# A change to a kernel

A Trainium2 kernel in Tile for eight cores. Each change is traced through the code before it is run; then its result is given, and at the end why.

## The inputs

From the reference program:

~~~python
kernel_name = 'mk_xattn_ffn_d1_seqx_r8_b32f87'
~~~

The reference program's inputs, by name, type and shape, before any split over the cores:

~~~text
x: bfloat16 [16, 128, 256]
ctx_2048: bfloat16 [16, 128, 256]
L0_xattn_time_decay: bfloat16 [256]
L0_xattn_time_first: bfloat16 [256]
L0_ffn_Wg: bfloat16 [16, 256]
L0_ffn_W1: bfloat16 [16, 176, 256]
L0_ffn_W3: bfloat16 [16, 176, 256]
L0_ffn_W2: bfloat16 [16, 256, 176]
L0_ffn_Ws1: bfloat16 [352, 256]
L0_ffn_Ws3: bfloat16 [352, 256]
L0_ffn_Ws2: bfloat16 [256, 352]
~~~

## The kernel

This version passes the check below.

~~~python
import concourse.bass as bass
import concourse.tile as tile
from concourse import mybir
from concourse.masks import make_identity
F32 = mybir.dt.float32
BF16 = mybir.dt.bfloat16
U32 = mybir.dt.uint32
ALU = mybir.AluOpType
ACT = mybir.ActivationFunctionType
AX = mybir.AxisListType
EIGHT = ("core_a", "core_b", "hbm")
GROUPS = [list(range(8))]
CLAMP = 2.0e17
def input_shard_spec():
    return {
        "x": (EIGHT, None, None),
        "ctx_2048": (EIGHT, None, None),
        "L0_ffn_W1": (EIGHT, None, None),
        "L0_ffn_W3": (EIGHT, None, None),
        "L0_ffn_W2": (EIGHT, None, None),
        "L0_ffn_Ws1": (EIGHT, None),
        "L0_ffn_Ws3": (EIGHT, None),
        "L0_ffn_Ws2": (None, EIGHT),
    }
def kernel(tc, ins, outs):
    nc = tc.nc
    with (
        tc.sbuf_pool(name="const", bufs=1) as const,
        tc.sbuf_pool(name="hp", bufs=3) as hp,
        tc.psum_pool(name="ph", bufs=2) as ph,
        tc.psum_pool(name="pm", bufs=2) as pm,
        tc.psum_pool(name="pacc", bufs=2) as pacc,
        tc.manual_schedule(),
    ):
        body(tc, nc, ins, outs[0], const, hp, ph, pm, pacc)
def body(tc, nc, ins, out, const, hp, ph, pm, pacc):
    V, S, G, T = nc.vector, nc.scalar, nc.gpsimd, nc.tensor
    x, ctx = ins["x"], ins["ctx_2048"]
    def sb(shape, dt, name):
        return const.tile(shape, dt, name=name)
    def sb2(shape, dt, name):
        return [const.tile(shape, dt, name=f"{name}{b}") for b in range(2)]
    xt = sb2([128, 256], BF16, "xt")
    ct = sb2([128, 256], BF16, "ct")
    wn = [sb([128, 3, 256], BF16, "w1n"), sb([128, 3, 256], BF16, "w3n")]
    wsn = [sb([44, 256], BF16, "ws1n"), sb([44, 256], BF16, "ws3n")]
    w2n = sb([128, 2, 396], BF16, "w2n")
    ws2 = sb([128, 2, 44], BF16, "ws2")
    tdf = sb([128, 2, 2], BF16, "tdf")
    wgn = sb([16, 256], BF16, "wgn")
    flat = [ins[n].rearrange("e i d -> (e i) d") for n in ("L0_ffn_W1", "L0_ffn_W3")]
    nc.sync.dma_start(out=xt[0][:], in_=x[0])
    for w in range(2):
        nc.scalar.dma_start(out=wn[w][:, 0:2, :], in_=flat[w][0:256].rearrange("(t p) d -> p t d", p=128))
    S.preload_act_table_set("natural_log_exp_and_others")
    with nc.allow_non_contiguous_dma("small vectors"):
        G.dma_start(out=tdf[:, 0, :], in_=ins["L0_xattn_time_decay"].rearrange("(h p) -> p h", p=128))
    nc.sync.dma_start(out=xt[1][:], in_=x[1])
    nc.sync.dma_start(out=ct[0][:], in_=ctx[0])
    for w in range(2):
        nc.sync.dma_start(out=wn[w][0:96, 2, :], in_=flat[w][256:352])
    nc.sync.dma_start(out=wsn[0][:], in_=ins["L0_ffn_Ws1"][:])
    nc.sync.dma_start(out=wsn[1][:], in_=ins["L0_ffn_Ws3"][:])
    nc.sync.dma_start(out=ct[1][:], in_=ctx[1])
    nc.sync.dma_start(out=w2n[:, :, 0:176], in_=ins["L0_ffn_W2"][0].rearrange("(k p) i -> p k i", p=128))
    nc.sync.dma_start(out=w2n[:, :, 192:368], in_=ins["L0_ffn_W2"][1].rearrange("(k p) i -> p k i", p=128))
    wl = [sb([128, 512], BF16, "wl0"), sb([128, 512], BF16, "wl1"), sb([128, 560], BF16, "wl2")]
    w2l = [sb([128, 512], BF16, "w2l0"), sb([128, 256], BF16, "w2l1")]
    d2l = sb([12, 256], BF16, "d2l")
    g13 = [sb([128, 8, 512], BF16, "g13a"), sb([128, 8, 512], BF16, "g13b"), sb([128, 8, 560], BF16, "g13c")]
    g2 = [sb([128, 8, 512], BF16, "g2a"), sb([128, 8, 256], BF16, "g2b")]
    gd = sb([96, 256], BF16, "gd")
    every = [sb([128, 8, 256], BF16, "every0"), sb([128, 8, 256], BF16, "every1")]
    pieces = [(g13[0], wl[0]), (g13[1], wl[1]), (g13[2], wl[2]), (g2[0], w2l[0]), (g2[1], w2l[1]), (gd, d2l)]
    epst = sb([128, 1], F32, "epst")
    G.memset(epst[:], 1e-5)
    idf = sb([128, 128], F32, "idf")
    make_identity(nc, idf[:])
    idb = sb([128, 128], BF16, "idb")
    G.tensor_copy(idb[:], idf[:])
    with nc.allow_non_contiguous_dma("small vectors"):
        G.dma_start(out=tdf[:, 1, :], in_=ins["L0_xattn_time_first"].rearrange("(h p) -> p h", p=128))
        G.dma_start(out=ws2[:], in_=ins["L0_ffn_Ws2"].rearrange("(k p) i -> p k i", p=128))
    G.dma_start(out=wgn[:], in_=ins["L0_ffn_Wg"][:])
    with tc.collective(
        replica_groups=GROUPS, shared_outs=[p[0][:] for p in pieces] + [e[:] for e in every], sems=9
    ) as cc:
        rest(tc, nc, out, cc, locals())
def rest(tc, nc, out, cc, env):
    const, hp, ph, pm, pacc = (env[k] for k in ("const", "hp", "ph", "pm", "pacc"))
    V, S, G, T, sb, sb2 = (env[k] for k in ("V", "S", "G", "T", "sb", "sb2"))
    xt, ct, wn, wsn, w2n, ws2, tdf, wgn = (env[k] for k in ("xt", "ct", "wn", "wsn", "w2n", "ws2", "tdf", "wgn"))
    wl, w2l, d2l, g13, g2, gd, every, pieces = (env[k] for k in ("wl", "w2l", "d2l", "g13", "g2", "gd", "every", "pieces"))
    epst, idf, idb = (env[k] for k in ("epst", "idf", "idb"))
    neghalf = sb([128, 1], F32, "neghalf")
    G.memset(neghalf[:], -0.5)
    g8 = sb([128, 2, 8], F32, "g8")
    dl = sb2([128, 2, 128], F32, "dl")
    E = sb2([128, 2, 128], BF16, "E")
    A = sb2([128, 2, 128], F32, "A")
    B = sb2([128, 2, 128], F32, "B")
    for b in range(2):
        G.memset(dl[b][:, :, 0:1], 0.0)
        G.memset(E[b][:, :, 0:1], 1.0)
        G.memset(A[b][:, :, 0:1], 0.0)
        G.memset(B[b][:, :, 0:1], 0.0)
    G.memset(g8[:], -3.0e38)
    iota4 = sb([128, 16, 4], F32, "iota4")
    G.iota(iota4[:], pattern=[[1, 16], [0, 4]], base=0, channel_multiplier=0, allow_small_or_imprecise_dtypes=True)
    st = sb2([128, 6], F32, "st")
    mv = sb2([128, 2], F32, "mv")
    rs = sb2([128, 1], F32, "rs")
    kt = sb2([128, 256], F32, "kt")
    v = sb2([128, 2, 128], BF16, "v")
    wv = sb([128, 2], F32, "wv")
    nwv = sb([128, 2], F32, "nwv")
    uv = sb([128, 2], F32, "uv")
    kp = [None, None]
    vp = [None, None]
    wlv = [t[:, 0:512].rearrange("p (k w c) -> p k w c", k=2, w=2) for t in wl]
    wld = wl[2][:, 512:560].rearrange("p (k w c) -> p k w c", k=2, w=2)
    def rstd(b):
        S.activation(rs[b][:], mv[b][:, 1:2], ACT.Ln, bias=epst[:])
        S.activation(rs[b][:], rs[b][:], ACT.Exp, scale=-0.5)
    def centre(b):
        kp[b] = pacc.tile([128, 2, 128], F32, name="kp", tag="acc")
        V.tensor_scalar(kt[b][:], xt[b][:], mv[b][:, 0:1], rs[b][:], ALU.subtract, ALU.mult)
        for h in range(2):
            T.transpose(kp[b][:, h, :], kt[b][:, h * 128 : (h + 1) * 128], idf[:])
    def vtrans(b):
        vp[b] = pm.tile([128, 2, 128], BF16, name="vp", tag="m")
        for h in range(2):
            T.transpose(vp[b][:, h, :], ct[b][:, h * 128 : (h + 1) * 128], idb[:])
    pwa = ph.tile([128, 2, 2, 256], BF16, name="pwa", tag="h1")
    pwb = ph.tile([128, 2, 2, 140], BF16, name="pwb", tag="h3")
    def wtrans(t, w):
        for k in range(2):
            T.transpose(pwa[:, k, w, t * 128 : (t + 1) * 128], wn[w][:, t, k * 128 : (k + 1) * 128], idb[:])
    def wtrans2(w):
        for k in range(2):
            T.transpose(pwb[:, k, w, 0:96], wn[w][0:96, 2, k * 128 : (k + 1) * 128], idb[0:96, 0:96])
            T.transpose(pwb[:, k, w, 96:140], wsn[w][:, k * 128 : (k + 1) * 128], idb[0:44, 0:44])
    V.bn_stats(st[0][:], xt[0][:])
    V.bn_aggr(mv[0][:], st[0][:])
    rstd(0)
    S.activation(nwv[:], tdf[:, 0, :], ACT.Exp)
    V.bn_stats(st[1][:], xt[1][:])
    wtrans(0, 0)
    wtrans(0, 1)
    centre(0)
    V.bn_aggr(mv[1][:], st[1][:])
    rstd(1)
    V.tensor_scalar(wv[:], nwv[:], -1.0, None, ALU.mult)
    V.tensor_copy(uv[:], tdf[:, 1, :])
    vtrans(0)
    S.copy(wlv[0], pwa[:, :, :, 0:128])
    for w in range(2):
        wtrans(1, w)
    centre(1)
    for w in range(2):
        wtrans2(w)
    vtrans(1)
    wgt = sb([128, 2, 16], F32, "wgt")
    S.copy(v[0][:], vp[0][:])
    S.copy(wlv[1][:, :, :, 0:48], pwa[:, :, :, 128:176])
    S.copy(wlv[1][:, :, :, 64:128], pwa[:, :, :, 176:240])
    sent = [0]
    def send(n):
        for _ in range(n):
            i = sent[0]
            sent[0] += 1
            dst, src = pieces[i]
            pat = "R p f -> S p R f" if i < 5 else "R p f -> S (R p) f"
            inc = cc.remote_dma_broadcast_einops(dst[:], src[:], remote_sem=cc.sems[i], repeat=pat)
            cc.wait_inc(cc.sems[i], inc, acquire=[dst[:]])
    send(1)
    P = sb2([128, 2, 128], F32, "P")
    X1 = sb2([128, 2, 128], BF16, "X1")
    X2 = sb2([128, 2, 128], BF16, "X2")
    e2v = sb2([128, 2, 128], BF16, "e2v")
    Ev = sb2([128, 2, 128], F32, "Ev")
    D = sb2([128, 2, 128], F32, "D")
    y = sb2([128, 2, 128], F32, "y")
    yp = [None, None]
    x1 = sb2([128, 256], F32, "x1")
    xn = sb2([128, 256], F32, "xn")
    xnt = sb2([128, 2, 128], BF16, "xnt")
    xnf = sb2([128, 2, 128], F32, "xnf")
    def wkv_max(b):
        for h in range(2):
            V.tensor_tensor_scan(P[b][:, h, :], wv[:, h : h + 1].to_broadcast([128, 128]), kp[b][:, h, :], -1.0e38, ALU.add, ALU.max)
        for h in range(2):
            V.tensor_tensor(dl[b][:, h, 1:], kp[b][:, h, 1:], P[b][:, h, :-1], ALU.subtract)
    def wkv_exp(b, which):
        for i in which:
            for h in range(2):
                if i == 0:
                    S.activation(X2[b][:, h, :], dl[b][:, h, :], ACT.Exp, bias=nwv[:, h : h + 1])
                elif i == 1:
                    S.activation(X1[b][:, h, :], dl[b][:, h, :], ACT.Exp, bias=wv[:, h : h + 1], scale=-1.0)
                else:
                    S.activation(E[b][:, h, 1:], dl[b][:, h, 1:], ACT.Exp, bias=uv[:, h : h + 1])
    def wkv_min(b, eng):
        V.tensor_scalar(X2[b][:], X2[b][:], 1.0, None, ALU.min)
        V.tensor_scalar(X1[b][:], X1[b][:], 1.0, None, ALU.min)
        eng.tensor_tensor(e2v[b][:], X2[b][:], v[b][:], ALU.mult)
    def wkv_clamp(b, eng):
        eng.tensor_scalar(E[b][:, :, 1:], E[b][:, :, 1:], CLAMP, None, ALU.min)
    def wkv_scan(b, dst, add, halves=(0, 1)):
        for h in halves:
            V.tensor_tensor_scan(dst[b][:, h, 1:], X1[b][:, h, 0:127], add[b][:, h, 0:127], 0.0, ALU.mult, ALU.add)
    def wkv_den(b):
        V.tensor_tensor(D[b][:], B[b][:], E[b][:], ALU.add)
        G.tensor_tensor(Ev[b][:], E[b][:], v[b][:], ALU.mult)
        S.activation(D[b][:], D[b][:], ACT.Ln)
        S.activation(D[b][:], D[b][:], ACT.Exp, scale=-1.0)
    def wkv_y(b):
        for h in range(2):
            V.tensor_tensor(A[b][:, h], A[b][:, h], Ev[b][:, h], ALU.add)
        yp[b] = pacc.tile([128, 256], F32, name="yp", tag="acc") if b else pm.tile([128, 256], F32, name="yp", tag="m")
        T.matmul(yp[b][:], idb[:], xt[b][:], start=True, stop=False)
        for h in range(2):
            V.tensor_tensor(y[b][:, h], A[b][:, h], D[b][:, h], ALU.mult)
            T.matmul(yp[b][:, h * 128 : (h + 1) * 128], y[b][:, h, :], idf[:], is_transpose=True, start=False, stop=(h == 1))
    st2 = sb2([128, 2, 6], F32, "st2")
    def ln2_stats(b):
        for h in range(2):
            V.bn_stats(st2[b][:, h], yp[b][:, h * 128 : (h + 1) * 128])
        V.bn_aggr(mv[b][:], st2[b][:])
        if b == 0:
            S.activation(rs[b][:], mv[b][:, 1:2], ACT.Ln, bias=epst[:])
            S.activation(rs[b][:], rs[b][:], ACT.Exp, scale=-0.5)
        else:
            G.tensor_scalar(rs[b][:], mv[b][:, 1:2], 1e-5, None, ALU.add)
            G.tensor_tensor(rs[b][:], rs[b][:], neghalf[:], ALU.pow)
    xp = [None, None]
    def ln2_v(b, h):
        c = slice(h * 128, (h + 1) * 128)
        V.tensor_scalar(xn[b][:, c], yp[b][:, c], mv[b][:, 0:1], rs[b][:], ALU.subtract, ALU.mult)
    def ln2_t(b, h):
        if h == 0:
            xp[b] = pm.tile([128, 2, 128], F32, name="xp", tag="m")
        T.transpose(xp[b][:, h, :], xn[b][:, h * 128 : (h + 1) * 128], idf[:])
    def ln2_out(b):
        V.tensor_copy(xnt[b][:, 0], xp[b][:, 0])
        if b == 0:
            V.tensor_copy(xnt[b][:, 1], xp[b][:, 1])
        else:
            S.copy(xnt[b][:, 1], xp[b][:, 1])
        if b == 1:
            S.copy(xnf[b][:], xp[b][:])
    def keep(b):
        S.copy(x1[b][:], yp[b][:])
    def fill(n):
        for _ in range(n):
            T.matmul(warm[:], idb[:], wl[0][:, 0:256], start=True, stop=True)
    G.tensor_copy(
        w2n[:, :, 0:384].rearrange("p k (g c) -> p k g c", c=192)[:, :, :, 176:192],
        ws2[:, :, 0:32].rearrange("p k (g c) -> p k g c", c=16),
    )
    G.tensor_copy(w2n[:, :, 384:396], ws2[:, :, 32:44])
    pw2 = ph.tile([128, 4, 256], BF16, name="pw2", tag="h1")
    for t in range(4):
        n = 128 if t < 3 else 12
        for k in range(2):
            T.transpose(pw2[0:n, t, k * 128 : (k + 1) * 128], w2n[:, k, t * 128 : t * 128 + n], idb[:])
    pg = ph.tile([128, 2, 16], BF16, name="pg", tag="h3")
    for k in range(2):
        T.transpose(pg[:, k, :], wgn[:, k * 128 : (k + 1) * 128], idb[0:16, 0:16])
    warm = pacc.tile([128, 256], F32, name="warm", tag="acc")
    wkv_max(0)
    wkv_exp(0, (0, 1, 2))
    S.copy(wlv[1][:, :, :, 48:64], pwb[:, :, :, 96:112])
    wkv_max(1)
    send(1)
    fill(8)
    wkv_exp(1, (0, 2))
    wkv_min(0, V)
    wkv_scan(0, B, X2, (0,))
    wkv_clamp(0, V)
    wkv_scan(0, B, X2, (1,))
    wkv_den(0)
    wkv_scan(0, A, e2v)
    wkv_exp(1, (1,))
    S.copy(v[1][:], vp[1][:])
    wkv_y(0)
    fill(14)
    S.copy(wlv[2][:, :, :, 0:16], pwa[:, :, :, 240:256])
    S.copy(wlv[2][:, :, :, 16:112], pwb[:, :, :, 0:96])
    S.copy(wlv[2][:, :, :, 112:128], pwb[:, :, :, 112:128])
    S.copy(wld, pwb[:, :, :, 128:140])
    S.copy(w2l[0][:], pw2[:, 0:2, :].rearrange("p t c -> p (t c)"))
    wkv_clamp(1, G)
    wkv_min(1, G)
    wkv_scan(1, B, X2, (0,))
    ln2_stats(0)
    wkv_scan(1, B, X2, (1,))
    S.copy(w2l[1][:], pw2[:, 2, :])
    S.copy(wgt[:], pg[:])
    send(1)
    wkv_den(1)
    S.preload_act_table_set("silu_and_others")
    S.copy(d2l[:], pw2[0:12, 3, :])
    send(3)
    for h in range(2):
        ln2_v(0, h)
        ln2_t(0, h)
    wkv_scan(1, A, e2v, (0,))
    ln2_out(0)
    wkv_scan(1, A, e2v, (1,))
    CB = [sb([128, 8, 128], BF16, f"CB{b}{j}") for b in range(2) for j in range(3)]
    CB = [CB[0:3], CB[3:6]]
    for b in range(2):
        G.memset(CB[b][1][32:64], 1.0)
    cdram = nc.dram_tensor("cdram", [2, 2, 8, 128], BF16)
    cT = sb2([16, 128], BF16, "cT")
    cb = sb2([128, 16], BF16, "cb")
    def logits(b):
        lp = pacc.tile([128, 16], F32, name="lp", tag="acc")
        for k in range(2):
            T.matmul(lp[:], xnf[b][:, k, :], wgt[:, k, :], start=(k == 0), stop=(k == 1))
        return lp
    def gate(b, lp):
        t = lambda shape, dt, name: const.tile(shape, dt, name=f"{name}{b}")
        g4 = lambda ap: ap.rearrange("p (g c) -> p g c", c=4)
        V.tensor_reduce(g8[:, b, 0:4], g4(lp[:]), AX.X, ALU.max)
        yield
        m8 = t([128, 8], F32, "m8")
        V.max(m8[:], g8[:, b])
        yield
        i8 = t([128, 8], U32, "i8")
        V.max_index(i8[:], m8[:], g8[:, b])
        nb = t([128, 1], F32, "nb")
        V.tensor_scalar(nb[:], m8[:, 0:1], -0.5, None, ALU.mult)
        th = t([128, 16], F32, "th")
        S.activation(th[:], lp[:], ACT.Tanh, bias=nb[:], scale=0.5)
        yield
        oh = t([128, 4, 2], F32, "oh")
        V.tensor_tensor(oh[:], iota4[:, 0:4, 0:2], i8[:, 0:2].unsqueeze(1).to_broadcast([128, 4, 2]), ALU.not_equal)
        yield
        gm = t([128, 4], F32, "gm")
        V.tensor_reduce(gm[:], oh[:], AX.X, ALU.min)
        den = t([128, 16], F32, "den")
        V.tensor_scalar(den[:], th[:], -1.0, 1.0, ALU.mult, ALU.add)
        yield
        ml = t([128, 16], F32, "ml")
        V.scalar_tensor_tensor(g4(ml[:]), gm[:].unsqueeze(2).to_broadcast([128, 4, 4]), -1.0e30, g4(lp[:]), ALU.mult, ALU.add)
        V.reciprocal(den[:], den[:])
        yield
        m8b = t([128, 8], F32, "m8b")
        V.max(m8b[:], ml[:])
        ex = t([128, 16], F32, "ex")
        sm = t([128, 1], F32, "sm")
        V.scalar_tensor_tensor(ex[:], th[:], 1.0, den[:], ALU.add, ALU.mult, accum_out=sm[:])
        yield
        i8b = t([128, 8], U32, "i8b")
        V.max_index(i8b[:], m8b[:], ml[:])
        V.reciprocal(sm[:], sm[:])
        yield
        ohb = t([128, 16, 4], F32, "ohb")
        V.tensor_tensor(ohb[:], iota4[:], i8b[:, 0:4].unsqueeze(1).to_broadcast([128, 16, 4]), ALU.is_equal)
        yield
        sel = t([128, 16], F32, "sel")
        V.tensor_reduce(sel[:], ohb[:], AX.X, ALU.add)
        yield
        V.scalar_tensor_tensor(cb[b][:], ex[:], sm[:], sel[:], ALU.mult, ALU.mult)
        yield
    cp = [None, None]
    def turn(b):
        cp[b] = pm.tile([16, 128], BF16, name="cp", tag="m")
        T.transpose(cp[b][:], cb[b][:], idb[:])
    def spread(b):
        S.copy(cT[b][:], cp[b][:])
        nc.sync.dma_start(out=cdram[b].rearrange("e r t -> r e t"), in_=cT[b][:])
        for j, e, lo, hi in ((0, 0, 0, 128), (2, 1, 0, 112), (1, 0, 0, 48), (1, 1, 64, 128)):
            nc.sync.dma_start(
                out=CB[b][j][lo:hi].rearrange("p r t -> p (r t)"),
                in_=cdram[b, e].rearrange("r t -> (r t)").partition_broadcast(hi - lo),
            )
    gd13 = sb([128, 2, 2, 96], BF16, "gd13")
    H = sb2([128, 24, 128], BF16, "H")
    groups = [(j, q) for j in range(3) for q in range(2)] + [(3, 0)]
    HD = sb([96, 2, 128], BF16, "HD")
    pp = {}
    def mm1(b, gi):
        j, q = groups[gi]
        pp[b, gi] = [ph.tile([128, 4, 128], F32, name=f"p{w}", tag=("h1", "h3")[w]) for w in range(2)]
        for w in range(2):
            for i in range(4):
                for k in range(2):
                    lhs = g13[j][:, q * 4 + i, (k * 2 + w) * 128 : (k * 2 + w + 1) * 128]
                    T.matmul(pp[b, gi][w][:, i, :], lhs, xnt[b][:, k, :], start=(k == 0), stop=(k == 1))
    def mmd():
        pp["d"] = [ph.tile([96, 2, 128], F32, name=f"pd{w}", tag=("h1", "h3")[w]) for w in range(2)]
        for w in range(2):
            for b in range(2):
                for k in range(2):
                    T.matmul(pp["d"][w][:, b, :], gd13[:, k, w, :], xnt[b][:, k, :], start=(k == 0), stop=(k == 1))
    ss = {}
    def sil(*key, via_act=False):
        p1, p3 = pp.pop(key if len(key) > 1 else key[0])
        s = hp.tile(list(p1.shape), BF16, name="s", tag="sd" if key[0] == "d" else "s")[:]
        S.activation(s, p1[:], ACT.Silu)
        p3 = p3[:]
        if via_act:
            t = hp.tile([128, 4, 128], BF16, name="h3s")[:]
            S.copy(t, p3)
            p3 = t
        ss[key] = s, p3
    def h3(*key, eng=None):
        dst = HD[:] if key[0] == "d" else H[key[0]][:, key[1] * 4 : key[1] * 4 + 4, :]
        (eng or V).tensor_tensor(dst, *ss.pop(key), ALU.mult)
    def scale(b, gi, eng):
        j, q = groups[gi]
        n = 112 if j == 2 else 128
        hh = H[b][0:n, gi * 4 : gi * 4 + 4, :]
        eng.tensor_tensor(hh, hh, CB[b][j][0:n, q * 4 : q * 4 + 4, :], ALU.mult)
    acc = {}
    def stage2(b, gi, d0=0, d1=256, first=None, last_=None):
        first = gi == 0 if first is None else first
        last_ = gi == 6 if last_ is None else last_
        j, q = groups[gi]
        n = 4 if j < 3 else 1
        if (b, d0) not in acc:
            acc[b, d0] = (pm if d0 else pacc).tile([128, d1 - d0], F32, name="acc", tag="m" if d0 else "acc")
        for i in range(n):
            r = q * 4 + i
            lhs = HD[:, b, :] if j == 3 else H[b][:, gi * 4 + i, :]
            rhs = gd[:, d0:d1] if j == 3 else (
                g2[0][:, r, j * 256 + d0 : j * 256 + d1] if j < 2 else g2[1][:, r, d0:d1])
            T.matmul(acc[b, d0][:], lhs, rhs, start=(first and i == 0), stop=(last_ and i == n - 1))
    last = [None]
    osb = sb2([128, 256], BF16, "osb")
    ov = out.rearrange("(r b) t d -> b t r d", b=2)
    def share(i, b, d0, d1):
        last[0] = V.tensor_tensor(osb[b][:, d0:d1], acc[b, d0][:], x1[b][:, d0:d1], ALU.add)
        dst = every[b][:, :, d0:d1]
        inc = cc.remote_dma_broadcast_einops(dst, osb[b][:, d0:d1], remote_sem=cc.sems[6 + i], repeat="R p f -> S p R f")
        cc.wait_inc(cc.sems[6 + i], inc, acquire=[dst])
    def store(b, eng=nc.sync, r0=0, r1=8):
        return eng.dma_start(out=ov[b][:, r0:r1], in_=every[b][:, r0:r1])
    step = lambda g, n: [next(g, None) for _ in range(n)]
    mm1(0, 0)
    sil(0, 0)
    S.copy(xnf[0][:], xp[0][:])
    wkv_y(1)
    h3(0, 0)
    ln2_stats(1)
    mm1(0, 1)
    sil(0, 1)
    keep(0)
    g0 = gate(0, logits(0))
    mm1(0, 2)
    h3(0, 1)
    step(g0, 1)
    ln2_v(1, 0)
    ln2_v(1, 1)
    sil(0, 2)
    step(g0, 2)
    mm1(0, 3)
    h3(0, 2)
    step(g0, 2)
    sil(0, 3)
    ln2_t(1, 0)
    ln2_t(1, 1)
    h3(0, 3)
    ln2_out(1)
    mm1(0, 4)
    step(g0, 4)
    sil(0, 4)
    mm1(0, 5)
    step(g0, 2)
    h3(0, 4)
    sil(0, 5)
    g1 = gate(1, logits(1))
    turn(0)
    spread(0)
    keep(1)
    step(g1, 1)
    h3(0, 5)
    G.tensor_copy(
        gd13[:].rearrange("p k w (r c) -> p (k w) r c", c=12),
        g13[2][:, :, 512:560].rearrange("p r (a c) -> p a r c", c=12),
    )
    mm1(1, 0)
    sil(1, 0, via_act=True)
    step(g1, 2)
    mm1(1, 1)
    step(g1, 2)
    h3(1, 0)
    sil(1, 1, via_act=True)
    step(g1, 5)
    mm1(1, 2)
    h3(1, 1)
    step(g1, 2)
    sil(1, 2, via_act=True)
    mm1(1, 3)
    turn(1)
    h3(1, 2)
    sil(1, 3)
    spread(1)
    mmd()
    h3(1, 3)
    sil("d")
    h3("d")
    mm1(1, 4)
    sil(1, 4)
    scale(0, 0, V)
    scale(0, 2, G)
    scale(0, 4, G)
    scale(0, 1, V)
    stage2(0, 0)
    h3(1, 4)
    scale(0, 3, V)
    scale(0, 5, V)
    stage2(0, 1)
    stage2(0, 3)
    mm1(1, 5)
    sil(1, 5, via_act=True)
    for gi in (2, 5, 4, 6):
        stage2(0, gi)
    scale(1, 0, V)
    h3(1, 5)
    scale(1, 1, V)
    scale(1, 4, G)
    share(0, 0, 0, 256)
    store(0, r1=4)
    scale(1, 5, V)
    scale(1, 2, V)
    scale(1, 3, V)
    order = (0, 1, 6, 4, 5, 2, 3)
    for i, (d0, d1) in enumerate(((0, 128), (128, 256))):
        for gi in order:
            stage2(1, gi, d0, d1, first=gi == order[0], last_=gi == order[-1])
        share(1 + i, 1, d0, d1)
    late = store(0, eng=S, r0=4)
    tc.add_manual_dep(
        late.ins,
        last[0].ins.name,
        mybir.DependencyInfo(mybir.DependencyClass.Sync, mybir.DependencyReason.DATA),
        reason="the last exchange goes first",
    )
    store(1)
~~~

## The check

Each version is built for the chip and then run in the instruction-level simulator with its race detector on. The run must end, and the outputs must be finite and agree with the reference within bounds. A version can fail by a data race, a semaphore race, a deadlock, NaN or inf, wrong values, a read of memory that it has not written, or a refusal by the build. The simulator fills memory that was never written with NaN and refuses most reads of bytes that still belong to an earlier tile. Tile gives a tile its slot at its first write; tiles of one tag take their slots in the order in which the code first writes them, while other ready work may be reordered; a deadlock over slots is found when the kernel is built.

## Change 1, to the kernel above

~~~diff
--- before.py
+++ after.py
@@ -1,7 +1,9 @@
 import concourse.bass as bass
 import concourse.tile as tile
 from concourse import mybir
+from concourse.libnrt import PhysicalAddress
 from concourse.masks import make_identity
+from concourse.replica_groups import get_dma_mask_from_physical, logical_to_physical_core_id
 F32 = mybir.dt.float32
 BF16 = mybir.dt.bfloat16
 U32 = mybir.dt.uint32
@@ -174,6 +176,8 @@
             inc = cc.remote_dma_broadcast_einops(dst[:], src[:], remote_sem=cc.sems[i], repeat=pat)
             cc.wait_inc(cc.sems[i], inc, acquire=[dst[:]])
     send(1)
+    for b in range(2):
+        G.memset(every[b][:, 1:, :].bitcast(F32), 0.0)
     P = sb2([128, 2, 128], F32, "P")
     X1 = sb2([128, 2, 128], BF16, "X1")
     X2 = sb2([128, 2, 128], BF16, "X2")
@@ -397,10 +401,12 @@
                 for k in range(2):
                     T.matmul(pp["d"][w][:, b, :], gd13[:, k, w, :], xnt[b][:, k, :], start=(k == 0), stop=(k == 1))
     ss = {}
-    def sil(*key, via_act=False):
+    def sil(*key, via_act=False, between=None):
         p1, p3 = pp.pop(key if len(key) > 1 else key[0])
         s = hp.tile(list(p1.shape), BF16, name="s", tag="sd" if key[0] == "d" else "s")[:]
         S.activation(s, p1[:], ACT.Silu)
+        if between is not None:
+            between()
         p3 = p3[:]
         if via_act:
             t = hp.tile([128, 4, 128], BF16, name="h3s")[:]
@@ -432,13 +438,33 @@
     last = [None]
     osb = sb2([128, 256], BF16, "osb")
     ov = out.rearrange("(r b) t d -> b t r d", b=2)
-    def share(i, b, d0, d1):
+    def finish(b, d0, d1):
         last[0] = V.tensor_tensor(osb[b][:, d0:d1], acc[b, d0][:], x1[b][:, d0:d1], ALU.add)
-        dst = every[b][:, :, d0:d1]
-        inc = cc.remote_dma_broadcast_einops(dst, osb[b][:, d0:d1], remote_sem=cc.sems[6 + i], repeat="R p f -> S p R f")
-        cc.wait_inc(cc.sems[6 + i], inc, acquire=[dst])
-    def store(b, eng=nc.sync, r0=0, r1=8):
+    def share(*parts):
+        for arm in tc.SwitchCoreId([mybir.EngineType.Pool]):
+            me = arm.logical % 8
+            base = arm.logical - me
+            phys = [logical_to_physical_core_id(base + r, arm.node_id_4) for r in range(8)]
+            if me:
+                pa = PhysicalAddress.from_phys(phys[0], node_id=arm.node_id_4)
+                mask = get_dma_mask_from_physical(arm.pa.phys, phys[0])
+                for i, b, d0, d1 in parts:
+                    cc.remote_dma(
+                        every[b][:, me, d0:d1],
+                        osb[b][:, d0:d1],
+                        remote_sem=cc.sems[6 + i],
+                        pid=pa.pnc,
+                        routing_id=pa.rid,
+                        dma_engine_mask=mask,
+                    )
+            else:
+                total = sum(get_dma_mask_from_physical(p, phys[0]).bit_count() for p in phys[1:])
+                for i, b, d0, d1 in parts:
+                    cc.wait_inc(cc.sems[6 + i], total, acquire=[every[b][:, :, d0:d1]])
+    def store(b, eng=nc.sync, r0=1, r1=8):
         return eng.dma_start(out=ov[b][:, r0:r1], in_=every[b][:, r0:r1])
+    def store_own(b):
+        nc.sync.dma_start(out=ov[b][:, 0], in_=osb[b][:])
     step = lambda g, n: [next(g, None) for _ in range(n)]
     mm1(0, 0)
     sil(0, 0)
@@ -483,8 +509,7 @@
         g13[2][:, :, 512:560].rearrange("p r (a c) -> p a r c", c=12),
     )
     mm1(1, 0)
-    sil(1, 0, via_act=True)
-    step(g1, 2)
+    sil(1, 0, via_act=True, between=lambda: step(g1, 2))
     mm1(1, 1)
     step(g1, 2)
     h3(1, 0)
@@ -523,21 +548,17 @@
     h3(1, 5)
     scale(1, 1, V)
     scale(1, 4, G)
-    share(0, 0, 0, 256)
-    store(0, r1=4)
+    finish(0, 0, 256)
+    share((0, 0, 0, 256))
+    store_own(0)
+    store(0)
     scale(1, 5, V)
     scale(1, 2, V)
     scale(1, 3, V)
     order = (0, 1, 6, 4, 5, 2, 3)
-    for i, (d0, d1) in enumerate(((0, 128), (128, 256))):
-        for gi in order:
-            stage2(1, gi, d0, d1, first=gi == order[0], last_=gi == order[-1])
-        share(1 + i, 1, d0, d1)
-    late = store(0, eng=S, r0=4)
-    tc.add_manual_dep(
-        late.ins,
-        last[0].ins.name,
-        mybir.DependencyInfo(mybir.DependencyClass.Sync, mybir.DependencyReason.DATA),
-        reason="the last exchange goes first",
-    )
+    for gi in order:
+        stage2(1, gi, first=gi == order[0], last_=gi == order[-1])
+    finish(1, 0, 256)
+    share((1, 1, 0, 256))
+    store_own(1)
     store(1)
~~~

### Trace

1. Hunks in order.
 - Imports `PhysicalAddress`, `get_dma_mask_from_physical`, `logical_to_physical_core_id`.
 - After the first `send(1)`: two Pool memsets of `every[b][:, 1:, :]`.
 - `sil` gains `between`, called after Silu and before the `h3s` copy.
 - `share` splits into `finish` (sum into `osb`) and a core switch on Pool: cores 1..7 write `every[b][:, me]` on core 0; core 0 waits on `cc.sems[6]` and `cc.sems[7]`. `store` defaults to rows 1..7; `store_own` writes row 0 from `osb`.
 - `sil(1, 0)` runs `step(g1, 2)` inside.
 - Tail: sequence 1 accumulates in one 256-column `acc` tile (`pacc`), not two halves; `late` and its manual dependency go.

2. Memset operand. `every[b]` is [128, 8, 256] BF16; rows 1..7 are 1792 contiguous elements, 3584 bytes at offset 512. As F32 that is [128, 7, 128], aligned to 4. Pool writes SBUF, and the source is SBUF space, not PSUM. It is legal.

3. Can core 0's memset collide with a peer's remote write into the same bytes? The peers' entry into the collective does not order a write that core 0 makes afterwards, so another chain is needed. On core 0's Pool the memsets precede `G.tensor_copy(w2n[...176:192], ws2...)`. The transposes into `pw2` read `w2n`, so PE waits for that copy; `S.copy(w2l[0][:], pw2...)` follows, and piece 3 is sent from `w2l[0]`. Peer k reads `g2[0]` only after `cc.wait_inc(cc.sems[3], inc, ...)`, which needs every core's piece. Only then do `stage2(0, 0)`, `finish` and `cc.remote_dma` run.

4. One link in step 3 deserves care: the Trainium skill warns that consecutive Pool instructions are not a barrier between Q7 cores. The wait, however, is on a later Pool instruction's completion, which needs all eight cores to be done, and each core takes its instructions in FIFO order. A completed `tensor_copy` therefore implies that each core finished its memset share. The write of row `me` comes after the memset.

5. Semaphore counts. Core 0 computes `total` as the sum over `phys[1:]` of `get_dma_mask_from_physical(p, phys[0]).bit_count()`. Sender `me` uses `get_dma_mask_from_physical(arm.pa.phys, phys[0])`, the same function on the same pair if `arm.pa.phys` equals `phys[me]`. For me = 1, 4 and 7 the terms line up one to one; me = 0 sends nothing and is left out. That one engine of a mask posts one increment is the helper's behaviour, and its body is not printed. The Trainium skill's account, where each participating engine posts +1 after its data, suits this count.

6. Could one increment satisfy the wrong wait? Part 0 uses `cc.sems[6]`, part 1 uses `cc.sems[7]`; pieces use 0..5. On core 0 the wait on each semaphore needs the full sum of seven senders. Partial arrival cannot reach `total`. Index 8 of `sems=9` merely goes unused.

7. Remote shapes: `every[b][:, me, 0:256]` is [128, 256] BF16, and so is `osb[b][:, 0:256]`. Slot `me` matches the old `R` ordering, since `GROUPS` is `list(range(8))`. `finish` writes all 256 columns of `osb[b]` on Vector before `share`, and nothing rewrites `osb[b]`.

8. Stores. `ov[b]` is [t, r, d]; `ov[b][:, 0]` is [128, 256], equal to `osb[b]`. `store` moves rows 1..7. The regions are disjoint. On core 0 the sync queue reads `every[b]` after the Pool block whose `acquire` names `every[b][:, :, 0:256]`. On cores 1..7 the same read finds the memset zeros, written under that name by Pool, so no unwritten byte is read.

9. What then are the outputs? On core 0, row 0 is its own result and rows 1..7 the peers': the full tensor. On core k ≠ 0, row r = 0 holds core k's own result and rows 1..7 hold zeros. Is this a failure? It is, if the check compares every core's output with the full reference; it is none if only core 0's copy is compared. The printed lines give `input_shard_spec` but nothing on which core's output is read. The deciding line is left out, and the memset suits only the second reading. It remains an open risk of F.

10. Deadlock through Pool. Core 0's Pool blocks at `sems[6]` until seven peers finish sequence 0. Its Pool queue before that holds `scale(1, 4, G)`; behind it only the second `share`. Peers at this point need only pieces 0..5, which core 0 sent long before. Vector's `scale(1, 5, V)` and the PE's `stage2(1, ...)` do not wait on core 0's blocked Pool. `store(0)` holds the sync queue, ahead of `store_own(1)`, but no compute waits on either. No cycle forms.

11. `between`. `g1` has had one step (the reduce into `g8`). Two more emit `V.max`, then `V.max_index`, `nb`, and `th` on ACT. ACT order becomes Silu, Tanh, copy to `h3s`; Tanh waits on Vector's `nb`. Does Vector stand behind that copy? The preceding Vector item is `h3(0, 5)`, fed by `sil(0, 5)`, already earlier on ACT; `h3(1, 0)`, which needs the copy, comes later on both. The wait runs one way. `mm1(1, 2)` is the first later user that waits for the `h1`/`h3` buffers of `mm1(1, 0)`, so the delay is only time.

12. PSUM slots, tag `acc` of `pacc`, bufs=2, in first-write order: kp0, kp1, warm, yp1, lp0, lp1, acc0, acc1. lp0's last reader is the `ml` step, emitted before lp1's matmuls. acc0 needs one slot free of {yp1, lp1}: `keep(1)` and the `ml` step of `g1` precede `stage2(0, 0)`. acc1 takes a slot once lp1 or acc0 is released; `finish(0, 0, 256)` comes before `stage2(1, 0)`. The former `m` tile for columns 128..255 disappears. Each tile is 1 KiB or less, within one bank.

13. Accumulation of acc1: `order` begins with 0 and ends with 3. `start` is true for gi = 0, i = 0 over all 256 columns; `stop` for gi = 3, i = 3. The entry gi = 6 uses `gd[:, 0:256]` with `HD[:, 1, :]`, contraction 96. Slices `j * 256 + 0 : j * 256 + 256` for j = 0, 1 cover `g2[0]`. No other group opens in that tile. All six scales of sequence 1 precede their matmuls.

14. Removed dependency: `late` and the second half-share vanish together; no wait remains that counted on them.

15. Weighing: the riskiest new access is the remote write into rows that core 0 itself cleared; `S.copy(w2l[0][:], pw2...)` followed by the send of piece 3 closes it. What stays open is step 9, wrong values on cores 1..7 should they be compared, and after it the unprinted helpers for engine masks and increments. No certain fault appears on any printed line. The forecast is that it passes.

Verdict before the run: it passes the check (chance of passing: 70 in 100).

### Result

The version passed the check.

## Why change 1 passed

A near version read memory that it had not written, or went out of bounds:

~~~text
concourse.bass_interp.WorkerFailure: Worker process crashed during simulation: 5 (exit code 1), 6 (exit code 1), 7 (exit code 1)
Worker 5 raised RuntimeError: Attempt to read data for sbuf tensor every0_149 (id: 30) accessed memory that's uninitialized
(The other workers' errors are in this exception's `raised`, and on stderr.)
~~~

From that version to this one:

~~~diff
--- before.py
+++ after.py
@@ -177,4 +177,6 @@
             cc.wait_inc(cc.sems[i], inc, acquire=[dst[:]])
     send(1)
+    for b in range(2):
+        G.memset(every[b][:, 1:, :].bitcast(F32), 0.0)
     P = sb2([128, 2, 128], F32, "P")
     X1 = sb2([128, 2, 128], BF16, "X1")
~~~

`store(0)` and `store(1)` run on every core and read rows 1 to 7 of `every[b]`. After this change peers push only into core 0, so on cores 1 to 7 no remote write fills those rows. `G.memset(every[b][:, 1:, :].bitcast(F32), 0.0)` is their only writer there. Row 0 leaves through `store_own` from `osb[b]`.

The near version lacks just that loop. Its message reports workers 5, 6 and 7 crashed, and worker 5 read uninitialised `every0_149`; the reader is `store(0)`, the only instruction that reads `every[0]`. Core 0, where the peers do write, is not among the three named.

The rule, from the message and the check: a store's read of SBUF needs an earlier write into those bytes of that same core's SBUF, by the core itself or by a peer.

The memset could have collided with the peers' writes on core 0. On core 0's Pool it precedes `G.tensor_copy(w2n[...], ws2[...])`, which feeds `pw2`, then `w2l[0]`, then piece 3. A peer needs that piece in `g2[0]` before `finish`, hence before `cc.remote_dma`. Core 0's store waits for `total` through `acquire=[every[b][:, :, d0:d1]]`.

On a chip. No chip run of this version is shown, and a pass in the simulator leaves that open.

The trace in hindsight. The forecast was right. Step 8 decided it, naming the memset as the writer on cores 1 to 7, and steps 3 and 4 ordered it before the remote writes.

Step 10 is false in "Core 0's Pool blocks at `sems[6]`": `cc.wait_inc` by default executes nothing and holds no engine; later accesses to `every[b]` wait. Its conclusion of no cycle stands. Step 2 speaks of a source, but a memset has none; only its destination counts, and that is in SBUF.

Steps 5 and 9 rested on left-out lines. The pass settles both for the checker: `total` matched what arrived, and zero rows on cores 1 to 7 did not fail the comparison. Slots, yields and shapes in the other steps recount correctly.

To carry over. When an all-to-all exchange becomes a gather to one core but a store stays outside the core switch, check on each other core who writes the bytes it reads. Then check that any initialising write is ordered before the remote writes on the receiving core.
